# A change to a kernel

A Trainium2 kernel in raw Bass. Each change is traced through the code before it is run; then its result is given, and at the end why.

## The inputs

From the reference program:

~~~python
kernel_name = 'mk_seq_preln_d1_jaxref_r4_531247'
_drawn_inputs = setup_inputs
def setup_inputs(seed: int=0):
    np.random.seed(seed)
    _w = jnp.asarray
    def _L0_attn_setup():
        import jax, jax.numpy as jnp
        import numpy as np
        D_MODEL = 256
        NHEAD = 16
        HEAD_DIM = D_MODEL // NHEAD
        key = jax.random.key(seed)
        ks = jax.random.split(key, 5)
        s = 1.0 / np.sqrt(D_MODEL)
        x = jax.random.normal(ks[0], (4, 512, D_MODEL), dtype=jnp.float32)
        W_qkv = jax.random.uniform(ks[1], (D_MODEL, 3 * D_MODEL), jnp.float32, -s, s)
        b_qkv = jax.random.uniform(ks[2], (3 * D_MODEL,), jnp.float32, -s, s)
        W_out = jax.random.uniform(ks[3], (D_MODEL, D_MODEL), jnp.float32, -s, s)
        b_out = jax.random.uniform(ks[4], (D_MODEL,), jnp.float32, -s, s)
        return {'x': x, 'W_qkv': W_qkv, 'b_qkv': b_qkv, 'W_out': W_out, 'b_out': b_out}
    _L0_attn_in = _L0_attn_setup()
    def _L0_ffn_setup():
        import jax, jax.numpy as jnp
        import numpy as np
        B, L, D, H, E, TOP_K = (4, 512, 256, 1024, 8, 2)
        LN_EPS = 1e-05
        key = jax.random.key(seed)
        ks = jax.random.split(key, 8)
        x = jax.random.normal(ks[0], (B, L, D), dtype=jnp.float32)
        gate_w = jax.random.normal(ks[1], (D, E), dtype=jnp.float32) / np.sqrt(D)
        w1 = jax.random.normal(ks[2], (E, D, H), dtype=jnp.float32) / np.sqrt(D)
        b1 = jnp.zeros((E, H), dtype=jnp.float32)
        w2 = jax.random.normal(ks[3], (E, H, D), dtype=jnp.float32) / np.sqrt(H)
        b2 = jnp.zeros((E, D), dtype=jnp.float32)
        gamma = jnp.ones((D,), dtype=jnp.float32)
        beta = jnp.zeros((D,), dtype=jnp.float32)
        return {'x': x, 'gate_w': gate_w, 'w1': w1, 'b1': b1, 'w2': w2, 'b2': b2, 'gamma': gamma, 'beta': beta}
    _L0_ffn_in = _L0_ffn_setup()
    _d = {'L0_attn_x': _L0_attn_in['x'], 'L0_attn_W_qkv': _L0_attn_in['W_qkv'], 'L0_attn_b_qkv': _L0_attn_in['b_qkv'], 'L0_attn_W_out': _L0_attn_in['W_out'], 'L0_attn_b_out': _L0_attn_in['b_out'], 'L0_ffn_gate_w': _L0_ffn_in['gate_w'], 'L0_ffn_w1': _L0_ffn_in['w1'], 'L0_ffn_b1': _L0_ffn_in['b1'], 'L0_ffn_w2': _L0_ffn_in['w2'], 'L0_ffn_b2': _L0_ffn_in['b2'], 'L0_ffn_gamma': _L0_ffn_in['gamma'], 'L0_ffn_beta': _L0_ffn_in['beta']}
    _x0 = _d['L0_attn_x']
    _d['L0_attn_x'] = jax.random.normal(jax.random.fold_in(jax.random.key(seed), 1), (8, 512, 256), dtype=_x0.dtype)
    del _x0
    return _d
def setup_inputs(seed=0):
    import zlib
    import numpy as np
    out = dict(_drawn_inputs(seed))
    spreads = {'L0_ffn_b1': (0.0, 0.314),
     'L0_ffn_b2': (0.0, 0.1),
     'L0_ffn_gamma': (1.0, 0.2),
     'L0_ffn_beta': (0.0, 0.1)}
    factors = {}
    for name, (base, spread) in spreads.items():
        noise = np.random.default_rng([zlib.crc32(name.encode()), seed]).standard_normal(out[name].shape)
        drawn = base * np.exp(spread * noise) if base else spread * noise
        out[name] = jnp.asarray(drawn.astype(out[name].dtype))
    for name, factor in factors.items():
        out[name] = (out[name] * factor).astype(out[name].dtype)
    return out
~~~

## The kernel

This version passes the check below. Parts that the changes do not touch are left out, as marked.

~~~python
import math
from contextlib import ExitStack
import concourse.bass as bass
import concourse.mybir as mybir
ALU = mybir.AluOpType
ACT = mybir.ActivationFunctionType
AX = mybir.AxisListType
F32 = mybir.dt.float32
F16 = mybir.dt.float16
BF16 = mybir.dt.bfloat16
I32 = mybir.dt.int32
P = 128
# ... lines 13 to 16 left out
        self.base, self.at, self.end = base, start, end
    def take(self, words, dt=F32, **dims):
        a, self.at = self.at, self.at + words
        assert self.at <= self.end, (self.at, self.end)
        v = self.base[:, a:a + words]
        if dt != F32:
            v = v.bitcast(dt)
        if dims:
            names = list(dims)
            v = v.rearrange(f"p ({' '.join(names)}) -> p {' '.join(names)}", **{k: dims[k] for k in names[1:]})
        return v
# ... lines 28 to 30 left out
    def wait_ge(self, sem, value):
        if value > self.past.get(sem, 0):
            self.past[sem] = value
            self.engine.wait_ge(sem, value)
class Steps:
    def __init__(self, sem):
        self.sem, self.count = sem, 0
    def mark(self, instruction):
        instruction.then_inc(self.sem, 1)
        self.count += 1
        return self.count
def build(nc, t):
    B, T, D = t["L0_attn_x"].shape
    E, _, F = t["L0_ffn_w1"].shape
    HD = 16
    H = D // HD
    SCALE = HD ** -0.5
    KC = D // P
# ... lines 49 to 52 left out
    HG = 4
    NG = H // HG
    UNITS = B * NG
# ... lines 56 to 61 left out
    PAIR, HALF_ROWS = 2, P // 2
    HQ = HG // PAIR
    STACK, TOPS = 3 * HD, 2
    BITS, SHIFT = 11, 13
    EW = 2 * KC * F
    HALF = EW // 4
    LATE = 2
    MIDDLE = range(2, E - LATE)
    EARLY = B
# ... lines 71 to 85 left out
    WIDTH = [P * c for c in CHUNKS]
    ctx = ExitStack()
    with ctx:
        sems = {}
        def sem(name):
            if name not in sems:
                sems[name] = ctx.enter_context(nc.semaphore(name))
            return sems[name]
        def dram(name, shape, dt):
            return nc.dram_tensor(name, shape, dt).ap()
        qk_dram = dram("qk_parts", (2, B, H, 3, HD, T), F16)
        v_dram = dram("v_rows", (B, T, H, HD), F32)
        o_dram = dram("weighed_values", (2, P, T), F32)
        inverse_dram = dram("inverse_sums", (2, HG, T), F32)
# ... lines 100 to 105 stand in the diff
        arena = ctx.enter_context(nc.sbuf_tensor("arena", [P, WORDS], F32))
        banks = ctx.enter_context(nc.psum_tensor("banks", [P, 8, 512], F32))
        keep = Area(arena, 0, 3088)
        ident = keep.take(P)
        ident_h = keep.take(P // 2, F16)
        mask_b = keep.take(P // 2, BF16)
        upper_b = keep.take(P // 2, BF16)
        ones_b = keep.take(P // 2, BF16)
        prefer = keep.take(E)
        gamma = keep.take(D)
        beta = keep.take(D)
        b_out = keep.take(D)
        w_out = keep.take(KC * D, k=KC, n=D)
        gate_w = keep.take(KC * E, k=KC, e=E)
        iota_16 = keep.take(P // 2, F16)
        token_of = keep.take(NT, I32)
        spare_row = keep.take(LOCAL, I32)
# ... lines 123 to 129 stand in the diff
        taken = keep.take(E)
        so_far = [keep.take(E) for _ in PARTS[:ALL + 1]]
        slot_token = [keep.take(n * c + LOCAL, I32) for _, n, _, c in PARTS]
        b1_now = [keep.take(FC) for _ in range(2)]
        share = keep.take(TC * E, c=TC, e=E)
        weight = [keep.take(TC) for _ in range(2)]
        weight_u = [keep.take(TC) for _ in range(2)]
        HEAD = keep.at
        S_TOP, S_SCALE, S_TMP, S_UNDO = stat[:, 0:8], stat[:, 8:12], stat[:, 16:24], stat[:, 24:28]
        UNDO_1, UNDO_2 = stat[:, 28:29], stat[:, 29:30]
        SCALE_W = [S_SCALE[:, 0:1], S_SCALE[:, 1:2]]
        SCALE_X, SCALE_H = S_SCALE[:, 2:3], S_SCALE[:, 3:4]
        Q_OWN, Q_ALL, Q_TMP, Q_SCALE, Q_UNDO = (qk_stat[:, a:a + n] for a, n in ((0, 4), (4, 4), (8, 4), (12, 2), (14, 2)))
        EXP_SCALE = qk_stat[:, 16:17]
        a2 = Area(arena, HEAD, WORDS)
        lent = Area(weights, (E - LATE) * EW, E * EW)
# ... lines 146 to 148 left out
        PT_AT, PT_LEN = (0, 640, 1024, 512), TT * (TT + 1) // 2 * P
        p_T = [area.take(HG * PT_LEN, h=HG, c=PT_LEN) for area in (lent, a2)]
        V_WIDE, V_LEN = 2 * HG * HD, TT * 2 * HG * HD
        v_one = [area.take(V_LEN) for area in (lent, a2)]
        v_blocks = [x[:, 0:TT * V_WIDE].rearrange("p (t d) -> p t d", t=TT) for x in v_one]
        LENT = -(-(HG * PT_LEN + V_LEN) // HALF)
        assert LENT == late_dram.shape[0] and LENT * HALF == 3 * EW // 2
        o_raw = a2.take(T)
        o_dense = [a2.take(T) for _ in range(KC)]
        o_inverse = [a2.take(T) for _ in range(KC)]
        sums = [a2.take(HG * TT) for _ in range(2)]
        turned = a2.take(KC * T, k=KC, t=T)
        x2 = a2.take(TT * D, t=TT, d=D)
        rows = a2.take(TT * D, t=TT, d=D)
        W_AT = a2.at
        w_parts = a2.take(EW // 4, F16, s=2, w=F)
# ... lines 165 to 170 stand in the diff
        top_T = a2.take(P // 2, F16)
        moments = a2.take(TT * 6, t=TT, s=6)
        mean_var = a2.take(TT * 2, t=TT, s=2)
        newton = [a2.take(2 * TT, n=2, t=TT) for _ in range(3)]
        shift = a2.take(2 * TT, n=2, t=TT)
        one_more = a2.take(TT)
        logit = a2.take(TT * E, t=TT, e=E)
        g1, g2 = a2.take(TT * E, t=TT, e=E), a2.take(TT * E, t=TT, e=E)
        first, second, gap, one, share_1 = (a2.take(TT) for _ in range(5))
        choice = a2.take(TT * TOPK * E, t=TT, k=TOPK, e=E)
        orders = a2.take(TT * TOPK, t=TT, k=TOPK)
        chosen = a2.take(TT * E // 2, BF16, t=TT, e=E)
        before = a2.take(TT * E, t=TT, e=E)
# ... lines 184 to 188 left out
        a1 = Area(weights, MIDDLE.start * EW, MIDDLE.stop * EW)
# ... lines 190 to 220 left out
        w_sb = weights[:, :].rearrange("p (e w) -> p e w", e=E)
        w_16 = weights[:, :].bitcast(F16).rearrange("p (e m k s w) -> p e m k s w", e=E, m=2, k=2, s=2)
        matrices = [(e_, m_) for e_ in [*range(E - LATE, E), *range(E - LATE)] for m_ in range(2)]
        pieces = [(e_, m_, k_) for e_ in range(E) for m_ in range(2) for k_ in range(2)]
        late_pieces = pieces[4 * (E - LATE):4 * (E - LATE) + LENT]
# ... lines 226 to 228 left out
        for i in range(W_SPLITS):
            s_ = 0 if i < LENT else i % 2
# ... lines 231 to 234 left out
        def parts_of(i):
            e_, m_, k_ = splits[i]
            return (w_high, w_low) if i < LENT else (w_16[:, e_, m_, k_, 0, :], w_16[:, e_, m_, k_, 1, :])
        UNIT = 48
# ... lines 239 to 246 left out
        def at(tick, stage, n):
            table_of.setdefault(tick, []).append((stage, n))
        for u in range(UNITS):
# ... lines 250 to 254 left out
            at(base + 45, "mask", (u, 2))
            if u + 1 < UNITS:
                at(base - 14, "top_split", u + 1)
                at(base + 5, "top_turn", u + 1)
                at(base + 10, "top_copy", u + 1)
                at(base + 16, "top_in", u + 1)
            if u + 3 < UNITS:
                at(base - 4, "load_unit", u + 3)
            if u + 1 < UNITS:
                at(base + 54, "load_v", u + 1)
            after = base + UNIT
            for i, kt in enumerate(W_ORDER):
                at(after + (6, 16, 24, 34)[i], "weigh", (u, kt))
            at(after + 41, "copy_o", u)
# ... lines 269 to 286 stand in the diff
            at(base - 20, "load_raw", i)
            at(base, "high_weights", i)
            at(base + 9, "low_weights", i)
            if i < LENT:
                at(base + 15, "store_weights", i)
        for i in range(LENT):
            at(UNITS * UNIT - 4, "load_late", i)
        ranked_at = {}
        for b in range(B):
            base = (b + 1) * NG * UNIT
            at(base + 142, "load_again", b)
            at(base + 186, "with_bias", b)
            base += 78 if b == B - 1 else 8
            for half in range(2):
                at(base + 175 + 12 * half, "out_proj", (b, half))
                at(base + 181 + 12 * half, "copy_out", (b, half))
                at(base + 193 + 12 * half, "add_out", (b, half))
# ... lines 304 to 329 left out
            for step in range(6):
                at(base + 461 + 3 * step, "gate_weights", (b, step))
                at(base + 478 + 3 * step, "rank", (b, step))
            at(base + 505, "shares_out", b)
            for tt in range(TT):
                at(base + 506 + 12 * tt, "place", (b, tt))
            ranked_at[b] = base + 496
        for i, (batches, _, _, _) in enumerate(PARTS):
            base = max(ranked_at[batches - 1] + 16, 7 * NG * UNIT + 88) + (168 if i > ALL else 0)
            for step in range(16):
                at(base + 3 * step, "lay_out", (i, step))
            if i <= ALL:
                at(base + (8 if i == 0 else 56), "table", i)
            for e_ in range(E + 1):
# ... lines 344 to 351 stand in the diff
            if j + 1 < TILES:
                at(base, "turn", j + 1)
                at(base + 2, "bias", j + 1)
                at(base + 3, "turn_high", j + 1)
                at(base + 5, "turn_low", j + 1)
                for c2 in range(FC // 2):
                    at(base + 21 + 5 * c2, "hidden", (j + 1, c2))
                    at(base + 26 + 5 * c2, "gelu", (j + 1, c2))
                    at(base + 29 + 5 * c2, "split_hidden", (j + 1, c2))
                at(base + 46, "weigh_b2", j + 1)
            if j >= 0:
                for p in range(FC // 2):
                    at(base + 1 + 5 * p, "expert_out", (j, p))
                at(base + 25, "make_y", j)
                if j + 2 < TILES:
                    at(base + 8, "gather", j + 2)
# ... lines 368 to 375 left out
        for stage, n in timetable:
# ... lines 377 to 434 left out
        def rows_of(vector):
            return vector.partition_broadcast(P)
# ... lines 437 to 440 left out
        def tensor(pe):
# ... lines 442 to 452 left out
            def project(b):
                w.wait_ge(sem("w_qkv_in"), 48)
                w.wait_ge(sem("xT"), 2 * b + 2)
                for half in range(2):
                    for s in range(2):
                        tt = half * 2 + s
                        for k in range(KC):
                            m = pe.matmul(banks[:, (4, 7)[half], s * D:(s + 1) * D],
# ... lines 461 to 491 left out
            def maxima_scores(u, slot, j):
                half = slice(HALF_ROWS * j, HALF_ROWS * j + STACK)
# ... lines 494 to 496 left out
                for h, qt, to in blocks:
                    pe.matmul(bank[:, to:to + (qt + 1) * P], q_st[u % 4][half, h, qt * P:qt * P + P],
                              k_st[u % 4][half, h, 0:(qt + 1) * P], start=(to == 0), stop=False, skip_group_check=True)
# ... lines 500 to 516 left out
            def scores_T(u, i, number):
                j, blocks = E_USES[i]
                half = slice(HALF_ROWS * j, HALF_ROWS * j + STACK + TOPS)
                if before_use[number] is not None:
                    w.wait_ge(*turn_free(number))
                for h, kt, to in blocks:
                    m = pe.matmul(turn_bank(number)[:, to:to + T - kt * P], k_st[u % 4][half, h, kt * P:kt * P + P],
                                  q_st[u % 4][half, h, kt * P:T], start=True, stop=True)
# ... lines 525 to 564 left out
            def out_proj(b, half):
                w.wait_ge(sem("o_divided"), KC * (b + 1))
                w.wait_ge(sem("vectors_in"), 96)
                bank = take_side("out_proj", (b, half))
                for s in range(2):
                    tt = 2 * half + s
# ... lines 571 to 609 left out
            def expert_weights(j, m_):
                return weights[:, :].bitcast(F16)[:, bass.ds(expert_of[j] * (2 * EW) + m_ * EW, EW)]
            def hidden(j, c2):
# ... lines 613 to 619 left out
                w.wait_ge(sem("late_in"), 16 * LENT)
# ... lines 621 to 681 left out
        def scalar(act):
# ... lines 683 to 688 left out
            def load_weights(e_, m_):
                act.dma_start(
                    w_sb[:, e_, m_ * EW // 2:(m_ + 1) * EW // 2].rearrange("p (c n) -> p c n", c=(KC, FC)[m_]),
                    t[("L0_ffn_w1", "L0_ffn_w2")[m_]][e_].rearrange("(c p) n -> p c n", p=P)).then_inc(
                    sem(f"w_in{m_}{e_}"), 16)
# ... lines 694 to 724 left out
                    act.activation(qk_full[number % 2], banks[:, 5 + c % 2, :], ACT.Identity, bias=b_qk[:, c:c + 1],
                                   scale=scale).then_inc(sem("qk_full"), 1)
                    if b == 0 and c == 0:
                        normalise(1)
                    if c == 1 and b + 1 < B:
                        turn(b + 1)
                    if (b, c) == (B - 1, 2):
                        w.wait_ge(sem("first_top"), 1)
                        copy_tops(banks[:, O_BANK, :]).then_inc(sem("first_top_copied"), 1)
            def copy_tops(bank):
                return act.copy(top_T[0:TOPS * HG * TT, :], bank.bitcast(F16)[0:TOPS * HG * TT, 0:P])
            def exponentials(u, i):
                for s in range(2):
# ... lines 738 to 744 stand in the diff
                    h, kt, _ = blocks[0]
                    if kt == 2:
                        act.activation(p_T[u % 2][:, j:HG:PAIR, 2 * T:PT_LEN], bank.rearrange("p (h c) -> p h c", h=2),
                                       ACT.Exp, scale=EXP_SCALE).then_inc(sem("exped"), 1)
                    else:
                        act.activation(p_T[u % 2][:, PAIR * h + j, PT_AT[kt]:PT_AT[kt] + T], bank, ACT.Exp,
                                       scale=EXP_SCALE).then_inc(sem("exped"), 1)
            def top_copy(u):
                w.wait_ge(sem("side_made"), side_made("top_turn", u))
                w.wait_ge(sem("top_in"), 16 * PAIR * TOPS * u)
                copy_tops(side_bank("top_turn", u)).then_inc(sem("act_freed"), 1)
            def copy_o(u):
                w.wait_ge(sem("weighed"), TT * (u + 1))
# ... lines 758 to 783 left out
            def copy_out(b, half):
                w.wait_ge(sem("side_made"), side_made("out_proj", (b, half)))
                if b > 0:
                    w.wait_ge(sem("side_made"), side_made("gate", b - 1))
                act.copy(turned[:, half, :], side_bank("out_proj", (b, half))).then_inc(sem("act_freed"), 1)
# ... lines 789 to 799 left out
            def high_weights(i):
                w.wait_ge(sem("scales"), 1)
                w.wait_ge(sem(f"raw_in{raw_buffer[i]}"), 16 * raw_count[i])
                if 0 < i < LENT:
                    w.wait_ge(sem("w_stored"), 32 * i)
                act.activation(parts_of(i)[0], w_raw[raw_buffer[i]], ACT.Copy, scale=SCALE_W[splits[i][1]]).then_inc(
                    sem("w_high"), 1)
            def load_late(i, e_, m_, k_):
                w.wait_ge(sem("weighed"), TT * (UNITS - 1))
                w.wait_ge(sem("w_stored"), 32 * LENT)
                act.dma_start(w_16[:, e_, m_, k_, :, :], late_dram[i]).then_inc(sem("late_in"), 16)
# ... lines 811 to 829 left out
            def weigh_b2(j):
# ... lines 831 to 836 left out
                for c in range(CHUNKS[j]):
                    m = act.activation(weighed_b2[j % 2][:, c, :], b2_all[:, bass.ds(expert * D, D)], ACT.Copy,
# ... lines 839 to 889 left out
        def vector(v):
# ... lines 891 to 934 left out
            def qk_scales():
                w.wait_ge(sem("w_qkv_in"), 48)
                for i in range(2):
                    v.tensor_reduce(Q_OWN[:, i:i + 1], w_qkv[:, :, i * D:(i + 1) * D], AX.XY, ALU.max,
                                    apply_absolute_value=True)
                    m = v.tensor_reduce(Q_OWN[:, 2 + i:3 + i], b_qk[:, KC * i:KC * (i + 1)], AX.X, ALU.max,
                                        apply_absolute_value=True)
# ... lines 942 to 963 left out
            def project(b, following):
                for half in range(2):
                    w.wait_ge(sem("v_made"), 2 * b + half + 1)
                    if b > 0:
                        w.wait_ge(sem("v_store"), 16 * b)
                    v.tensor_tensor(
                        v_out[:, 2 * half:2 * half + 2, :].rearrange("p s (g d h) -> p s g h d", g=NG, h=HG),
                        banks[:, (4, 7)[half], :].rearrange("p (s g h d) -> p s g h d", s=2, g=NG, h=HG),
                        b_v.rearrange("p (g h d) -> p g h d", g=NG, h=HG).unsqueeze(1).broadcast_to(
                            [P, 2, NG, HG, HD]), ALU.add).then_inc(sem("v_added"), 1)
                for c in range(2 * KC):
                    number = 2 * KC * b + c
                    for _ in range(8):
                        next(following, None)
                    if b >= OPEN:
                        for slot in opening[c]:
                            maxima(b - OPEN, slot)
# ... lines 981 to 1001 stand in the diff
                m = own.mark(v.scalar_tensor_tensor(S_TOP[:, 3:4], S_TOP[:, 2:3], float(D), S_TOP[:, 0:1],
                                                    ALU.mult, ALU.mult))
                w.wait_ge(own.sem, m)
                m = own.mark(both(S_TOP[:, 3:4], S_TOP[:, 3:4], S_TOP[:, 4:5], ALU.add))
                w.wait_ge(own.sem, m)
                m = own.mark(v.tensor_scalar(S_TMP[:, 0:4].bitcast(I32), S_TOP[:, 0:4].bitcast(I32), 23, None,
                                             ALU.logical_shift_right))
                w.wait_ge(own.sem, m)
                m = own.mark(v.tensor_scalar(S_TMP[:, 0:4].bitcast(I32), S_TMP[:, 0:4].bitcast(I32), 80.0, 200.0,
                                             ALU.max, ALU.min))
                w.wait_ge(own.sem, m)
                own.mark(v.tensor_scalar(S_TMP[:, 4:8].bitcast(I32), S_TMP[:, 0:4].bitcast(I32), -1.0,
                                         float(127 * 2 + 14), ALU.mult, ALU.add))
                m = own.mark(v.tensor_scalar(S_TMP[:, 0:4].bitcast(I32), S_TMP[:, 0:4].bitcast(I32), -14.0, None, ALU.add))
                w.wait_ge(own.sem, m)
                own.mark(v.tensor_scalar(S_SCALE.bitcast(I32), S_TMP[:, 4:8].bitcast(I32), 23, None, ALU.logical_shift_left))
                m = own.mark(v.tensor_scalar(S_UNDO.bitcast(I32), S_TMP[:, 0:4].bitcast(I32), 23, None,
# ... lines 1019 to 1022 left out
            def maxima(u, slot):
# ... lines 1024 to 1027 left out
                if slot == 4:
                    m = v.tensor_reduce(out[:, :, :, 1], pair.rearrange("p j (h k) -> p j h k", h=2), AX.X, ALU.max,
                                        negate=True)
                elif slot % 2 == 0:
                    m = v.tensor_reduce(out[:, :, slot // 2, 3], pair, AX.X, ALU.max, negate=True)
                else:
                    v.tensor_reduce(out[:, :, slot // 2, 2], pair[:, :, 0:3 * P], AX.X, ALU.max, negate=True)
                    m = v.tensor_reduce(out[:, :, slot // 2, 0], pair[:, :, 3 * P:T], AX.X, ALU.max, negate=True)
                m.then_inc(sem("maxed"), 1)
            def invert(u):
# ... lines 1038 to 1041 left out
            def add_out(b, half):
                w.wait_ge(sem("with_bias"), b + 1)
                w.wait_ge(*side_out("out_proj", (b, half)))
                own_x = x2[:, 2 * half:2 * half + 2, :]
                v.tensor_tensor(own_x, turned[:, half, :].rearrange("p (s d) -> p s d", s=2), own_x,
# ... lines 1047 to 1077 left out
            def choose(b, step):
# ... lines 1079 to 1084 left out
                if part == 0:
                    i = v.tensor_reduce(top_, src, AX.X, ALU.max)
# ... lines 1087 to 1090 left out
                elif part == 3:
                    i = v.tensor_reduce(order, g1, AX.X, ALU.max)
# ... lines 1093 to 1127 left out
            def rank_of(b, step):
# ... lines 1129 to 1150 left out
                elif step == 2:
                    i = v.tensor_reduce(rank, by_choice, AX.X, ALU.add)
# ... lines 1153 to 1164 left out
            def low_weights(i):
                w.wait_ge(sem("w_high"), i + 1)
                if 0 < i < LENT:
                    w.wait_ge(sem("w_stored"), 32 * i)
                high, low = parts_of(i)
                v.scalar_tensor_tensor(low, w_raw[raw_buffer[i]], SCALE_W[splits[i][1]], high, ALU.mult,
                                       ALU.subtract).then_inc(sem("w_low"), 1)
            laid_at = [0]
            def lay_out(i, step):
# ... lines 1174 to 1201 left out
                elif step in (5, 6, 7, 8):
# ... lines 1203 to 1206 left out
                    elif step == 6:
                        m = own.mark(v.tensor_reduce(odd[:, 0:1], odd, AX.X, ALU.add))
# ... lines 1209 to 1227 left out
                elif step == 13:
                    own.mark(v.tensor_tensor(taken, taken, newly, ALU.add))
                    m = own.mark(v.tensor_reduce(own_tiles, ended[:, 0:n, :], AX.X, ALU.add))
# ... lines 1231 to 1237 left out
            def lay_slots(i, e_):
                if e_ == E and i < ALL:
# ... lines 1240 to 1242 left out
                to = v.value_load(first_chunk[0:1, e_:e_ + 1], min_val=0, max_val=PARTS[i][1] * PARTS[i][3])
                if e_ == E:
                    v.tensor_copy(slot_token[i][:, bass.ds(to, LOCAL)], spare_row).then_inc(sem("laid_out"), 1)
                    return
                rows_from = table[:, e_, 0:LOCAL]
                if i > 0:
                    start = v.value_load(source_chunk[0:1, e_:e_ + 1], min_val=0, max_val=LOCAL)
                    rows_from = table[:, e_, bass.ds(start, LOCAL)]
                m = v.tensor_copy(slot_token[i][:, bass.ds(to, LOCAL)], rows_from)
                if e_ < E - 1 or i >= ALL:
# ... lines 1253 to 1255 left out
            def stage_bias(j):
# ... lines 1257 to 1260 left out
                v.tensor_copy(b1_now[j % 2], b1_sb.rearrange("p e c -> p (e c)")[:, bass.ds(which * FC, FC)]).then_inc(
                    sem("staged"), 1)
            def turn_low(j):
# ... lines 1264 to 1279 left out
                v.tensor_reduce(weight[s][:, 0:n], share[:, 0:n, :], AX.X, ALU.add).then_inc(sem("weight"), 1)
# ... lines 1281 to 1300 left out
                    w.wait_ge(sem("added"), 16 * CHUNKS_TO[j - 1])
                for c in range(CHUNKS[j]):
                    m = v.scalar_tensor_tensor(y[s][:, c, :], banks[:, 6, c * D:(c + 1) * D],
                                               weight_u[s][:, c:c + 1], weighed_b2[s][:, c, :], ALU.mult, ALU.add)
                m.then_inc(sem("y_made"), 1)
            numbers()
            for _ in know_rows(0):
                pass
            qk_scales()
            for _ in know_rows(1):
                pass
            qk_scales_2()
            v.memset(rows[:, :, :], 0.0).then_inc(sem("rows_zero"), 1)
            for b in range(B):
# ... lines 1315 to 1324 stand in the diff
                if stage == "combo":
                    later, slot = divmod(M_SLOTS * n[0] + n[1] + AHEAD, M_SLOTS)
                    if later < UNITS:
                        maxima(later, slot)
# ... lines 1329 to 1335 stand in the diff
                    find_scales_2()
                elif stage == "low_weights":
                    low_weights(n)
                elif stage == "add_out":
                    add_out(*n)
                elif stage == "moments":
                    moments_of(*n)
                elif stage == "variance":
                    variance(n)
                elif stage == "rsqrt":
                    rsqrt(*n)
                elif stage == "shifts":
                    shifts(n)
                elif stage == "gamma" and n >= B - 2:
# ... lines 1350 to 1373 left out
        def gpsimd(g):
# ... lines 1375 to 1383 left out
                            channel_multiplier=1)
            g.affine_select(out=ident_h, in_=ident_h, compare_op=ALU.not_equal, fill=1.0, base=0, pattern=[[-1, P]],
                            channel_multiplier=1)
            g.affine_select(out=mask_b, in_=mask_b, compare_op=ALU.is_ge, fill=NEG, base=0, pattern=[[-1, P]],
                            channel_multiplier=1)
            g.affine_select(out=upper_b, in_=upper_b, compare_op=ALU.is_gt, fill=0.0, base=0, pattern=[[1, P]],
                            channel_multiplier=-1)
            g.iota(b_out[:, 0:P].bitcast(I32), [[1, P]], base=0, channel_multiplier=0)
            g.iota(b_out[:, P:P + E].bitcast(I32), [[-1, E]], base=E, channel_multiplier=0)
            g.iota(spare_row, [[0, LOCAL]], base=N, channel_multiplier=1)
            g.iota(token_of, [[P, NT]], base=0, channel_multiplier=1).then_inc(sem("consts"), 1)
            w.wait_ge(sem("qk_own"), 1)
            g.partition_all_reduce(Q_ALL, Q_OWN, P, bass.bass_isa.ReduceOp.max).then_inc(sem("qk_all"), 1)
            g.memset(v_blocks[1][:, :, HG * HD:V_WIDE], 1.0)
# ... lines 1398 to 1404 stand in the diff
                if u > 1:
                    w.wait_ge(sem("side_made"), side_made("top_turn", u - 1))
                elif u == 1:
                    w.wait_ge(sem("first_top"), 1)
                m = own.mark(g.tensor_scalar(top_small, top[u % 2], 2.0 ** -SHIFT, None, ALU.mult))
                w.wait_ge(own.sem, m)
                m = own.mark(g.tensor_copy(top_part[:, 0], top_small))
                w.wait_ge(own.sem, m)
                g.tensor_tensor(top_part[:, 1], top_small, top_part[:, 0], ALU.subtract).then_inc(sem("top_split"), 1)
            def divide(b, k):
                for half in range(2):
                    w.wait_ge(sem(f"inverse_moved{half}"), 16 * (KC * b + k + 1))
                    w.wait_ge(sem(f"o_moved{half}"), 32 * (KC * b + k + 1))
                g.tensor_tensor(o_inverse[k], o_dense[k], o_inverse[k], ALU.mult).then_inc(sem("o_divided"), 1)
            def place(b, tt):
# ... lines 1420 to 1424 left out
                for k in range(TOPK):
                    g.indirect_dma_start(
                        slots_dram[:, :], bass.IndirectOffsetOnAxis(slot_index[b % 2][:, tt, k:k + 1], 0),
# ... lines 1428 to 1441 left out
            def gather(j):
# ... lines 1443 to 1451 left out
                for c in range(CHUNKS[j]):
                    g.indirect_dma_start(
                        gathered[j % 3][:, c, :], None, rows_dram[:, :],
                        bass.IndirectOffsetOnAxis(slot_of(j, c), 0)).then_inc(sem(f"gathered{j % 3}"), 16)
# ... lines 1456 to 1459 left out
            def scatter(j):
                w.wait_ge(sem("y_made"), j + 1)
                w.wait_ge(sem("acc_out"), 16 * PARTS[PART_OF[j]][0])
                for c in range(CHUNKS[j]):
                    if j > 0 and (c == 0 or PART_OF[j] >= ALL):
                        w.wait_ge(sem("added"), 16 * (CHUNKS_TO[j] + c))
                    g.indirect_dma_start(
                        acc_dram[:, :], bass.IndirectOffsetOnAxis(slot_of(j, c), 0),
                        y[j % 2][:, c, :], None, compute_op=ALU.add).then_inc(sem("added"), 16)
            top_split(0)
            for stage, n in timetable:
                if stage == "mask":
                    mask(*n)
                elif stage == "top_split":
                    top_split(n)
                elif stage == "divide":
# ... lines 1476 to 1485 stand in the diff
                    g.tensor_tensor(x2, x2, over_tiles(b_out), ALU.add).then_inc(sem("with_bias"), 1)
                elif stage == "gamma" and n < B - 2:
                    w.wait_ge(sem("rows_scaled"), n + 1)
                    m = own.mark(g.tensor_tensor(rows, rows, over_tiles(gamma), ALU.mult))
                elif stage == "beta" and n < B - 2:
                    w.wait_ge(own.sem, m)
                    g.tensor_tensor(rows, rows, over_tiles(beta), ALU.add).then_inc(
                        sem("beta_added"), 1)
                elif stage == "gather":
                    gather(n)
                elif stage == "scatter":
                    scatter(n)
        def sync(sp):
            w = Once(sp)
            sp.dma_start(w_qkv, t["L0_attn_W_qkv"].rearrange("(k p) n -> p k n", p=P)).then_inc(sem("w_qkv_in"), 16)
            bias = t["L0_attn_b_qkv"]
            sp.dma_start(b_qk, bias[0:2 * D].rearrange("(c p) -> p c", p=P), allow_slow_non_contiguous=True).then_inc(
                sem("w_qkv_in"), 16)
            sp.dma_start(b_v, rows_of(bias[2 * D:3 * D])).then_inc(sem("w_qkv_in"), 16)
            w.wait_ge(sem("numbers"), 1)
            sp.dma_start(gamma, rows_of(t["L0_ffn_gamma"])).then_inc(sem("vectors_in"), 16)
            sp.dma_start(beta, rows_of(t["L0_ffn_beta"])).then_inc(sem("vectors_in"), 16)
            sp.dma_start(b_out, rows_of(t["L0_attn_b_out"])).then_inc(sem("vectors_in"), 16)
            sp.dma_start(w_out, t["L0_attn_W_out"].rearrange("(k p) n -> p k n", p=P)).then_inc(sem("vectors_in"), 16)
            sp.dma_start(gate_w, t["L0_ffn_gate_w"].rearrange("(k p) e -> p k e", p=P)).then_inc(sem("vectors_in"), 16)
            sp.dma_start(b1_sb, t["L0_ffn_b1"].rearrange("e (c p) -> p e c", p=P),
                         allow_slow_non_contiguous=True).then_inc(sem("vectors_in"), 16)
            sp.dma_start(slots_dram.rearrange("(e p c) o -> p e (c o)", e=E, p=P),
                         spare_row.unsqueeze(1).broadcast_to([P, E, LOCAL])).then_inc(sem("spare_slots"), 16)
            w.wait_ge(sem("rows_zero"), 1)
            sp.dma_start(rows_dram[N:N + P, 0:D], rows[:, 0, :]).then_inc(sem("spare_rows"), 16)
            sp.dma_start(rows_dram[N:N + P, D:ROW], rows[:, 1, 0:E]).then_inc(sem("spare_rows"), 16)
            for b in range(PARTS[0][0], B):
                sp.dma_start(rows_dram[b * T:(b + 1) * T, 0:D].rearrange("(t p) d -> p t d", p=P), rows).then_inc(
                    sem("spare_rows"), 16)
                sp.dma_start(rows_dram[b * T:(b + 1) * T, D:ROW].rearrange("(t p) e -> p t e", p=P),
                             rows[:, :, 0:E]).then_inc(sem("spare_rows"), 16)
            w.wait_ge(sem("spare_rows"), 32 * (B - PARTS[0][0] + 1))
            sp.dma_start(acc_dram[N:N + P, :], rows[:, 0, :]).then_inc(sem("spare_acc"), 16)
            def load_unit(u):
                b, g = divmod(u, NG)
                s = u % 4
                if u >= 4:
                    w.wait_ge(sem("scored_T"), BANKS_A_UNIT * (u - 3))
                w.wait_ge(sem("memory_set"), 1)
                w.wait_ge(*qk_stored(g // 2, b))
                w.wait_ge(*qk_stored(KC + g // 2, b))
                for j in range(PAIR):
                    here = slice(HALF_ROWS * j, HALF_ROWS * j + STACK)
                    for stack, which in ((q_st[s], 0), (k_st[s], 1)):
                        sp.dma_start(stack[here, :, :],
                                     qk_dram[which, b, g * HG + j:(g + 1) * HG:PAIR].rearrange("h s d t -> (s d) h t")
                                     ).then_inc(sem(f"qk_in{s}"), 16)
            def load_v(u):
                b, g = divmod(u, NG)
# ... lines 1541 to 1547 stand in the diff
            def keep_o(u):
                w.wait_ge(sem("o_copied"), u + 1)
                if u >= 2:
                    w.wait_ge(sem(f"o_moved{u % 2}"), 32 * (u // 2))
                sp.dma_start(o_dram[u % 2], o_raw).then_inc(sem("o_kept"), 16)
            def move_o(u):
                b, g = divmod(u, NG)
                k, half = divmod(g, 2)
                if b > 0:
                    w.wait_ge(sem("o_divided"), KC * (b - 1) + k + 1)
                w.wait_ge(sem("o_kept"), 16 * (u + 1))
                if u >= 2:
                    w.wait_ge(sem(f"inverse_kept{u % 2}"), 16 * (u // 2))
                heads = o_dram[u % 2].rearrange("(h s) t -> h s t", h=HG)
                sp.dma_start(o_dense[k][HG * HD * half:HG * HD * (half + 1), :], heads[:, 0:HD, :]).then_inc(
                    sem(f"o_moved{u % 2}"), 16)
                sp.dma_start(sums[u % 2], heads[:, HD, :].rearrange("h (a c) -> h a c", c=HG * TT)).then_inc(
                    sem(f"o_moved{u % 2}"), 16)
            def keep_inverse(u):
# ... lines 1567 to 1569 left out
                sp.dma_start(inverse_dram[u % 2].rearrange("h (a c) -> (h a) c", c=HG * TT), sums[u % 2]).then_inc(
                    sem(f"inverse_kept{u % 2}"), 16)
            def move_inverse(u):
                b, g = divmod(u, NG)
                k, half = divmod(g, 2)
# ... lines 1575 to 1577 left out
                sp.dma_start(o_inverse[k][HG * HD * half:HG * HD * (half + 1), :],
                             inverse_dram[u % 2].unsqueeze(1).broadcast_to([HG, HD, T])).then_inc(
                    sem(f"inverse_moved{u % 2}"), 16)
            def load_raw(i, e_, m_, k_):
                if raw_before[i] is not None:
                    w.wait_ge(sem("w_low"), raw_before[i] + 1)
                elif i > 0:
                    w.wait_ge(sem("w_stored"), 32 * LENT)
                n = (KC, FC)[m_]
                sp.dma_start(
                    w_raw[raw_buffer[i]].rearrange("p (c n) -> p c n", c=n // 2),
                    t[("L0_ffn_w1", "L0_ffn_w2")[m_]][e_].rearrange("(c p) n -> p c n", p=P)[
                        :, k_ * (n // 2):(k_ + 1) * (n // 2), :]).then_inc(sem(f"raw_in{raw_buffer[i]}"), 16)
            def store_weights(i):
                w.wait_ge(sem("w_low"), i + 1)
                for s_, part in enumerate(parts_of(i)):
                    sp.dma_start(late_dram[i, :, s_, :], part).then_inc(sem("w_stored"), 16)
            def load_again(b):
                if b > 0:
                    w.wait_ge(sem("acc_out"), 16 * b)
                sp.dma_start(x2, t["L0_attn_x"][b].rearrange("(t p) d -> p t d", p=P)).then_inc(sem("x_again"), 16)
            def load_table(i):
                batches = PARTS[i][0]
                for half in range(2):
                    w.wait_ge(sem(f"placed{half}"), 16 * TT * TOPK * ((batches + 1 - half) // 2))
# ... lines 1603 to 1605 left out
                sp.dma_start(table[:, :, 0:LOCAL], slots_dram.rearrange("(e p c) o -> p e (c o)", e=E, p=P)).then_inc(
                    sem("table_in"), 16)
            def top_in(u):
# ... lines 1609 to 1613 left out
                for s in range(TOPS):
                    for j in range(PAIR):
                        row, first_row = HALF_ROWS * j + STACK + s, (PAIR * s + j) * HQ * TT
                        sp.dma_start(q_st[u % 4][row:row + 1, :, :].rearrange("o h (t c) -> o (h t) c", c=P),
                                     top_T[first_row:first_row + HQ * TT, :]).then_inc(sem("top_in"), 16)
            for b in range(B):
                for c in range(2 * KC):
                    if c == 0:
                        w.wait_ge(sem("v_added"), 2 * b + 2)
                        w.wait_ge(sem("memory_set"), 1)
                        sp.dma_start(v_dram[b].rearrange("(t p) h d -> p t (h d)", p=P),
# ... lines 1625 to 1627 left out
                    for block, part in enumerate(((0, 1, 0), (0, 0, 1))[which]):
                        sp.dma_start(qk_dram[which, b, head:head + P // HD, block, :, :], qk_part[b % 2][c][:, part, :]).then_inc(
# ... lines 1630 to 1636 left out
            for stage, n in timetable:
# ... lines 1638 to 1646 left out
                    move_o(n)
                elif stage == "keep_inverse":
                    keep_inverse(n)
                elif stage == "move_inverse":
                    move_inverse(n)
                elif stage == "store_weights":
                    store_weights(n)
                elif stage == "load_raw":
                    load_raw(n, *splits[n])
                elif stage == "table":
                    load_table(n)
                elif stage == "b2":
                    w.wait_ge(sem("weighed"), TT * UNITS)
# ... lines 1660 to 1665 stand in the diff
                                 rows).then_inc(sem("rows_out"), 16)
                elif stage == "shares_out":
                    w.wait_ge(sem("shares"), n + 1)
                    sp.dma_start(rows_dram[n * T:(n + 1) * T, D:ROW].rearrange("(t p) e -> p t e", p=P),
                                 shares).then_inc(sem("shares_out"), 16)
                elif stage == "acc_out":
                    w.wait_ge(sem("summed"), n + 1)
                    sp.dma_start(acc_dram[n * T:(n + 1) * T, :].rearrange("(t p) d -> p t d", p=P), x2).then_inc(
                        sem("acc_out"), 16)
            w.wait_ge(sem("added"), 16 * CHUNKS_TO[TILES])
        block = ctx.enter_context(nc.Block())
        block.tensor(tensor)
        block.scalar(scalar)
# ... lines 1679 to 1699 left out
~~~

## The check

Each version is built for the chip and then run in the instruction-level simulator with its race detector on. The run must end, and the outputs must be finite and agree with the reference within bounds. A version can fail by a data race, a semaphore race, a deadlock, NaN or inf, wrong values, a read of memory that it has not written, or a refusal by the build. The simulator fills memory that was never written with NaN and refuses most reads of bytes that still belong to an earlier tile.

## Change 1, to the kernel above

~~~diff
--- before.py
+++ after.py
@@ -100,6 +100,7 @@
         rows_dram = dram("token_rows", (N + P, ROW), F32)
         acc_dram = t["out"]
         slots_dram = dram("slot_tokens", (E * N, 1), I32)
+        tops_dram = dram("tops_of_rows", (P, 5), F32)
         late_dram = dram("late_weights", (6, P, 2, HALF), F16)
         weights = ctx.enter_context(nc.sbuf_tensor("weights", [P, E * EW], F32))
         WORDS = 20440
@@ -123,7 +124,7 @@
         running = keep.take(E)
         b1_sb = keep.take(E * FC, e=E, c=FC)
         stat = keep.take(32)
-        tops = keep.take(2 * E, m=2, e=E)
+        tops = keep.take(2 * 2 * E, m=2, h=2, e=E)
         qk_stat = keep.take(24)
         tile_f = keep.take(TILES)
         tile_of = keep.take(TILES, I32)
@@ -165,6 +166,7 @@
         w_high, w_low = w_parts[:, 0, :], w_parts[:, 1, :]
         w_raw = [a2.take(HALF), w_parts.rearrange("p s w -> p (s w)").bitcast(F32)]
         W_END = a2.at
+        all_rows_tops = w_raw[1][:, 0:5 * P]
         top = [a2.take(HG * TT, j=PAIR, h=HQ, t=TT) for _ in range(2)]
         top_small = a2.take(HG * TT, j=PAIR, h=HQ, t=TT)
         top_part = a2.take(TOPS * HG * TT // 2, F16, s=TOPS, j=PAIR, h=HQ, t=TT)
@@ -269,18 +271,20 @@
             late = u >= UNITS - 2
             at(after + 51, "keep_o", u)
             at(after + (84 if late else 70), "move_o", u)
-            at(after + (130 if late else 98), "invert", u)
-            at(after + (136 if late else 104), "keep_inverse", u)
-            at(after + (176 if late else 128 if u % NG else 158), "move_inverse", u)
+            at(after + (130 if late else 102), "invert", u)
+            at(after + (136 if late else 112), "keep_inverse", u)
+            at(after + (176 if late else 136 if u % NG else 158), "move_inverse", u)
             if u % 2 == 1:
                 at(after + (216 if late else 156), "divide", divmod(u // 2, KC))
         for i in range(len(matrices) - EARLY):
             at(i * 36 + 30, "load_weights", i + EARLY)
-            at(i * 36 + 90, "magnitude", i + EARLY)
-        at(8 * 36 + 60, "find_scales", 0)
-        at(8 * 36 + 74, "all_tops", 0)
-        at(8 * 36 + 92, "find_scales_2", 0)
-        split_ticks = [392 + 32 * i for i in range(LENT)]
+            at(i * 36 + 92, "magnitude", (i + EARLY, 0))
+            at(i * 36 + 110, "magnitude", (i + EARLY, 1))
+        at(8 * 36 + 78, "find_scales", 0)
+        at(8 * 36 + 86, "keep_tops", 0)
+        at(8 * 36 + 94, "spread_tops", 0)
+        at(8 * 36 + 114, "find_scales_2", 0)
+        split_ticks = [410 + 38 * i for i in range(LENT)]
         split_ticks += [base + tick for base in range(3 * NG * UNIT, 7 * NG * UNIT, NG * UNIT)
                         for tick in (66, 84, 114, 130, 146, 162, 178)][:W_SPLITS - LENT]
         for i, base in enumerate(split_ticks):
@@ -344,8 +348,8 @@
                 at(base + (54 if i == 0 else 80) + 4 * e_, "lay_slots", (i, e_))
         over = UNITS * UNIT
         TILE_TICKS = 42
-        at(over - 58, "gather", 0)
-        at(over - 52, "gather", 1)
+        at(over - 27, "gather", 0)
+        at(over - 10, "gather", 1)
         at(over + 36, "b2", 0)
         for j in range(-1, TILES):
             base = over + 58 + TILE_TICKS * j
@@ -738,7 +742,7 @@
                     if u >= 2:
                         w.wait_ge(sem("weighed"), TT * (u - 1))
                     else:
-                        w.wait_ge(sem("tops"), 2 * LATE)
+                        w.wait_ge(sem("tops"), 2 * 2 * LATE)
                     j, blocks = E_USES[2 * i + s]
                     w.wait_ge(sem("scored_T"), exp_use(u, 2 * i + s) + 1)
                     bank = turn_bank(first_use[("combo", (u, i))] + s)
@@ -981,21 +985,26 @@
                     w.wait_ge(sem("qk_full"), number + 1)
                     both(qk_part[b % 2][c][:, 1, :], qk_full[number % 2], qk_part[b % 2][c][:, 0, :], ALU.subtract).then_inc(
                         sem("qk_low"), 1)
-            def magnitude(i):
+            def magnitude(i, halves):
                 e_, m_ = matrices[i]
                 w.wait_ge(sem(f"w_in{m_}{e_}"), 16)
-                v.tensor_reduce(tops[:, m_, e_:e_ + 1], w_sb[:, e_, m_ * EW // 2:(m_ + 1) * EW // 2], AX.X, ALU.max,
-                                apply_absolute_value=True).then_inc(sem("tops"), 1)
+                for half in halves:
+                    a = m_ * EW // 2 + half * EW // 4
+                    v.tensor_reduce(tops[:, m_, half, e_:e_ + 1], w_sb[:, e_, a:a + EW // 4], AX.X, ALU.max,
+                                    apply_absolute_value=True).then_inc(sem("tops"), 1)
             def find_scales():
                 w.wait_ge(sem("vectors_in"), 96)
-                w.wait_ge(sem("tops"), 2 * E)
-                v.tensor_reduce(S_TMP[:, 0:2], tops, AX.X, ALU.max)
+                w.wait_ge(sem("tops"), 2 * 2 * E)
+                v.tensor_reduce(S_TMP[:, 0:2], tops, AX.XY, ALU.max)
                 v.tensor_reduce(S_TMP[:, 2:3], gamma, AX.X, ALU.max, apply_absolute_value=True)
                 v.tensor_reduce(S_TMP[:, 3:4], beta, AX.X, ALU.max, apply_absolute_value=True)
                 v.tensor_reduce(S_TMP[:, 4:5], b1_sb, AX.XY, ALU.max, apply_absolute_value=True).then_inc(sem("own_tops"), 1)
             def find_scales_2():
-                w.wait_ge(sem("all_tops"), 1)
+                w.wait_ge(sem("all_tops"), 16)
                 root = math.ceil(math.sqrt(D))
+                m = own.mark(v.tensor_reduce(S_TOP[:, 0:5], all_rows_tops.rearrange("p (q c) -> p c q", c=5), AX.X,
+                                             ALU.max))
+                w.wait_ge(own.sem, m)
                 m = own.mark(v.scalar_tensor_tensor(S_TOP[:, 2:3], S_TOP[:, 2:3], float(root), S_TOP[:, 3:4],
                                                     ALU.mult, ALU.add))
                 w.wait_ge(own.sem, m)
@@ -1315,10 +1324,10 @@
                 i = (b + 1) // 2 + 1
                 project(b, know_rows(i) if b % 2 == 1 and i < len(together) else iter(()))
                 if b % 2 == 0 and b > 0:
-                    magnitude(b - 2)
-                    magnitude(b - 1)
-            magnitude(B - 2)
-            magnitude(B - 1)
+                    magnitude(b - 2, (0, 1))
+                    magnitude(b - 1, (0, 1))
+            magnitude(B - 2, (0, 1))
+            magnitude(B - 1, (0, 1))
             for slot in range(AHEAD - 2 * M_SLOTS):
                 maxima(2, slot)
             for stage, n in timetable:
@@ -1329,7 +1338,7 @@
                 elif stage == "invert":
                     invert(n)
                 elif stage == "magnitude":
-                    magnitude(n)
+                    magnitude(n[0], n[1:])
                 elif stage == "find_scales":
                     find_scales()
                 elif stage == "find_scales_2":
@@ -1398,7 +1407,7 @@
             for s in range(4):
                 m = g.memset(k_st[s], float(2 ** SHIFT))
             m.then_inc(sem("memory_set"), 1)
-            w.wait_ge(sem("tops"), 2 * LATE)
+            w.wait_ge(sem("tops"), 2 * 2 * LATE)
             g.memset(v_blocks[0][:, :, HG * HD:V_WIDE], 1.0).then_inc(sem("ones_set"), 1)
             def top_split(u):
                 w.wait_ge(sem("maxed"), M_SLOTS * (u + 1))
@@ -1476,10 +1485,6 @@
                     divide(*n)
                 elif stage == "place":
                     place(*n)
-                elif stage == "all_tops":
-                    w.wait_ge(sem("own_tops"), 1)
-                    g.partition_all_reduce(S_TOP[:, 0:5], S_TMP[:, 0:5], P, bass.bass_isa.ReduceOp.max).then_inc(
-                        sem("all_tops"), 1)
                 elif stage == "with_bias":
                     w.wait_ge(sem("x_again"), 16 * (n + 1))
                     w.wait_ge(sem("vectors_in"), 96)
@@ -1541,7 +1546,7 @@
                 if u >= 2:
                     w.wait_ge(sem("weighed"), TT * (u - 1))
                 w.wait_ge(sem("v_store"), 16 * (b + 1))
-                w.wait_ge(sem("tops"), 2 * LATE)
+                w.wait_ge(sem("tops"), 2 * 2 * LATE)
                 sp.dma_start(v_blocks[u % 2][:, :, 0:HG * HD],
                              v_dram[b].rearrange("(t p) h d -> p t (h d)", p=P)[
                                  :, :, g * HG * HD:(g + 1) * HG * HD]).then_inc(sem(f"v_in{u % 2}"), 16)
@@ -1660,6 +1665,13 @@
                     sp.dma_start(b2_all, rows_of(t["L0_ffn_b2"].rearrange("e d -> (e d)"))).then_inc(sem("b2_in"), 16)
                 elif stage == "load_again":
                     load_again(n)
+                elif stage == "keep_tops":
+                    w.wait_ge(sem("own_tops"), 1)
+                    sp.dma_start(tops_dram, S_TMP[:, 0:5]).then_inc(sem("tops_kept"), 16)
+                elif stage == "spread_tops":
+                    w.wait_ge(sem("tops_kept"), 16)
+                    sp.dma_start(all_rows_tops, tops_dram.rearrange("q c -> (q c)").partition_broadcast(P)).then_inc(
+                        sem("all_tops"), 16)
                 elif stage == "rows_out":
                     w.wait_ge(sem("beta_added"), n + 1)
                     sp.dma_start(rows_dram[n * T:(n + 1) * T, 0:D].rearrange("(t p) d -> p t d", p=P),
~~~

### Trace

**Step 1. Hunks in order.**
- New DRAM buffer `tops_dram` (128, 5).
- `tops` grows from 16 to 32 words, so `HEAD` and every later arena offset shift.
- `all_rows_tops` aliases `w_raw[1][:, 0:640]`, which is `w_parts`.
- Ticks: invert, keep_inverse and move_inverse for non-late units; magnitude in two halves; find_scales; new keep_tops and spread_tops; find_scales_2; the first LENT splits.
- `gather` 0 and 1 issue later.
- Waits on `tops` become `2 * 2 * LATE` in exponentials, gpsimd and load_v.
- `magnitude`, `find_scales` and `find_scales_2` are rewritten. The early calls pass `(0, 1)`, the timetable call passes `n[0], n[1:]`.
- gpsimd loses `all_tops`; sync gains two DMAs with semaphores `tops_kept` and `all_tops` (16).

**Step 2. Space.** `keep` grows by 16 words under a limit of 3088, and `a2` by the same shift under 20440. `PARTS`, `TILES` and lines 146-148 and 184-188 are left out, so neither total can be formed. The growth is 64 bytes per partition, and `WORDS` itself is unchanged. The shift is a multiple of 64 bytes, so element alignment holds. Nothing printed shows an overflow.

**Step 3. The `tops` count.** E = 8 gives 16 matrices and LATE = 2. `matrices` begins with experts 6 and 7, both `m_`, so indices 0 to 3 are the late ones. Early calls run in order: b=2 gives 0,1; b=4 gives 2,3; b=6 gives 4,5; after the loop 6,7. Each call now increments twice, so a value of 8 = `2 * 2 * LATE` means matrices 0-3 were completely read. Does the timetable keep the rest complete? For i'=0 the halves sit at 92 and 110, for i'=1 at 128 and 146, for i'=7 at 344 and 362. Then `find_scales` at 288+78 = 366 waits for 32 = `2 * 2 * E`, and 16 matrices times 2 is 32. `n[1:]` is `(0,)` or `(1,)`, which the loop accepts. All increments come from one engine in queue order. Whether an unprinted line waits on `tops` cannot be seen.

**Step 4. The halves.** `a = m_ * 2048 + half * 1024`, width `EW // 4` = 1024: the starts are 0, 1024, 2048 and 3072, which cover 4096 exactly. The output `tops[:, m_, half, e_:e_+1]` is [P, 1]. All 32 words are written before the `AX.XY` reduction of [P, 2, 2, 8] to [P, 2] into `S_TMP[:, 0:2]`. The maximum is the same as before.

**Step 5. The DRAM round trip.** Can the SP read of `S_TMP` precede the four reduces? Only the last increments `own_tops`; the Trainium skill says VectorE is strict FIFO and that the next op starts after the pipe empties, so one increment on the last covers the earlier ones. `keep_tops` waits `own_tops` 1 and increments `tops_kept` by 16. `spread_tops` waits `tops_kept` 16. This wait is needed, since the Trainium skill states that two DMAs on one queue are not ordered and that only the full 16 means landed. The wait is there. The read-back is 640 words per partition in order (q c), shape [128, 640] on both sides. `partition_broadcast` on a flattened one-dimensional DRAM vector is the form that `b2_all` uses. A source may repeat.

**Step 6. find_scales_2.** It waits `all_tops` 16, the complete single DMA. `"p (q c) -> p c q", c=5` gives [P, 5, 128], and X reduces q into `S_TOP[:, 0:5]`. Column order is w1, w2, gamma, beta, b1, as `S_TMP` was written. The reduce is marked, and `w.wait_ge(own.sem, m)` precedes the first use of `S_TOP[:, 2:3]`. Later writes to `S_TMP[:, 0:4]` follow `all_tops`, hence follow `tops_kept`, hence the DMA's read of `S_TMP`. No write-after-read gap remains.

**Step 7. The alias.** `all_rows_tops` lies on `w_high`/`w_low`. Next writer: `high_weights(0)` waits `scales`, which is reached after the reduce has been waited on. `w_raw[1]` as a raw buffer is loaded only after that: for i > 0 with no predecessor, `load_raw` waits `w_stored` 32*6. Raw loads for i < LENT must use `w_raw[0]`, because parts 0-5 go to `w_parts`; the raw load at 390 therefore does not touch the alias. Could an earlier tenant of `W_AT`..`W_END` still be live? The lines that may lend it are left out. The spread DMA follows `own_tops`, which follows the whole vector projection loop and every magnitude; the old first write by `high_weights(0)` rested on nearly that frontier.

**Step 8. SP blocking.** At 374 SP stalls on vector's tick 366, and at 382 on its own DMA into `tops_dram`. Does vector up to 366 need SP work after 374? Tick 366 lies in unit 7. `load_unit(10)` is at 332 and comes first; `vectors_in` is issued at the start; `w_in` comes from ACT, whose last `load_weights` is at 7*36+30 = 282. The look-ahead `maxima` need `load_unit` data two or three units ahead, already issued. The order 366, 374, 382, 402, 410 increases, so no cycle appears.

**Step 9. Split ticks.** LENT = ceil(5632/1024) = 6. Splits sit at 410, 448, 486, 524, 562, 600. `store_weights(0)` at 425 precedes `high_weights(1)` at 448; `load_raw(1)` at 428 follows `low_weights(0)` at 419. The next group begins at 576+66 = 642 with its load at 622, after `store_weights(5)` at 615 and `low_weights(5)` at 609. The order survives.

**Step 10. Inverse ticks.** Per unit: move_o 48u+118, invert 48u+150, keep_inverse 48u+160, move_inverse 48u+184 or, for u%4 = 0, 48u+206. For odd u the divide is at 48u+204; the partner's move is at most 48(u-1)+206 = 48u+158. `move_o(u)` waits `inverse_kept` of u-2, at 48u+64. `keep_inverse(u)` follows `move_inverse(u-2)`, at most 48u+110. At the seam, u=29 moves at 1576 and divides at 1596, while u=30 inverts at 1618. `out_proj` at 192b+375 follows the last divide at 192b+348. Each producer keeps a lower tick than its consumer.

**Step 11. Gather.** `over` = 1536: gather 0 at 1509, gather 1 at 1526, gather 2 at 1602, still increasing. Consumers `turn(0)` and `turn(1)` are at 1552 and 1594. A later position makes gpsimd block less; `lay_slots` reaches 1518 on vector, and no divide lies between 1509 and 1518.

**Step 12. Weighing.** No fault follows from the printed lines. The residual risks are the unformed `a2` total and an unseen wait on `tops`. The riskiest new access is the broadcast DMA into `w_parts`; before it, `w.wait_ge(sem("tops_kept"), 16)` closes it, and after it, the marked reduce ahead of `scales`. The forecast is a pass.

Verdict before the run: it passes the check (chance of passing: 85 in 100).

### Result

The version passed the check. It also gave the right result on a Trainium2 chip.

## Why change 1 passed

A near version deadlocked:

~~~text
DeadlockException: Deadlock detected!
simulate(): machine quiescent with 40 timeline(s) still parked — deadlock:
  core 0 I-1030: parked on SemWait { wait: SyncWait { sync_type: semaphore, id: 111, ant_name: Some("maxed"), wait_mode: sem_ge_imm, wait_value: Some(51), wait_reg: None }, receive_overhead_ns: 29 }
  core 0 I-19508: parked on SemWait { wait: SyncWait { sync_type: semaphore, id: 117, ant_name: Some("scored_T"), wait_mode: sem_ge_imm, wait_value: Some(82), wait_reg: None }, receive_overhead_ns: 8 }
[cut]
~~~

From that version to this one:

~~~diff
--- before.py
+++ after.py
@@ -281,9 +281,9 @@
             at(i * 36 + 92, "magnitude", (i + EARLY, 0))
             at(i * 36 + 110, "magnitude", (i + EARLY, 1))
-        at(8 * 36 + 70, "find_scales", 0)
-        at(8 * 36 + 80, "keep_tops", 0)
-        at(8 * 36 + 90, "spread_tops", 0)
-        at(8 * 36 + 110, "find_scales_2", 0)
-        split_ticks = [404 + 38 * i for i in range(LENT)]
+        at(8 * 36 + 78, "find_scales", 0)
+        at(8 * 36 + 86, "keep_tops", 0)
+        at(8 * 36 + 94, "spread_tops", 0)
+        at(8 * 36 + 114, "find_scales_2", 0)
+        split_ticks = [410 + 38 * i for i in range(LENT)]
         split_ticks += [base + tick for base in range(3 * NG * UNIT, 7 * NG * UNIT, NG * UNIT)
                         for tick in (66, 84, 114, 130, 146, 162, 178)][:W_SPLITS - LENT]
~~~

The easiest place to break was the vector queue's own order. `find_scales` waits `w.wait_ge(sem("tops"), 2 * 2 * E)`, which is 32, and every `tops` increment comes from `magnitude` on that same engine. The eight matrices reduced before the timetable give 16 increments. The last half in the timetable, `at(i * 36 + 110, "magnitude", (i + EARLY, 1))` with i = 7, is at tick 362. `at(8 * 36 + 78, "find_scales", 0)` is tick 366, so all 32 increments are issued before the wait.

The near version had `8 * 36 + 70`, tick 358. The half at 344 was issued before it and the half at 362 after it, so the wait would stand at 31 with its last increment queued behind it. VectorE is strict FIFO by the Trainium skill, so it can never pass. The rule comes from the code's counts plus that FIFO order. The code that walks the ticks is left out; ascending order is assumed.

The message fits but names no `tops` wait in its printed part. The parked waits on `maxed` 51 and `scored_T` 82 are likely downstream: a stopped vector queue issues no more `maxima`. The other moved ticks keep their order in both versions. The near version on a chip: not run.

The trace in hindsight. The forecast was right. Step 3 decided it: it puts the last halves "at 344 and 362" before `find_scales` at 366 and counts 32. Step 12 then names the broadcast DMA as the riskiest access; the near run points to the four ticks of step 3.

Step 5 overstates in "the next op starts after the pipe empties": the VectorE page adds that a next op that is not held starts earlier, and that the drain is no visibility fence. Its conclusion, that one increment on the last reduce covers the earlier ones, is not shown false: the check's race detector raised nothing against it.

Steps 8, 10 and 11 take unit base 48u and the part ticks from left-out lines; step 7 guesses the raw buffers and the area's earlier use. The result settles step 2's space doubt and step 3's unseen `tops` wait for this version.

To carry over. When an increment is split in two and one half is scheduled later, check that the last increment's tick still precedes any wait for the full count on the same in-order queue.
